# A change to a kernel

A Trainium2 kernel in raw Bass. Each change is traced through the code before it is run; then its result is given, and at the end why.

## The inputs

From the reference program:

~~~python
kernel_name = 'mk_recurrent_d1_jaxref_r8_6560c7'
~~~

The reference program's inputs, by name, type and shape:

~~~text
L0_attn_x: float32 [8, 512, 128]
L0_attn_Wq: float32 [8, 128, 128]
L0_attn_bq: float32 [8, 128]
L0_attn_Wk: float32 [8, 128, 128]
L0_attn_bk: float32 [8, 128]
L0_attn_Wv: float32 [8, 128, 128]
L0_attn_bv: float32 [8, 128]
L0_attn_Wo: float32 [8, 128, 128]
L0_attn_bo: float32 [8, 128]
L0_attn_g1: float32 [8, 128]
L0_attn_be1: float32 [8, 128]
L0_attn_g2: float32 [8, 128]
L0_attn_be2: float32 [8, 128]
L0_attn_W1: float32 [8, 128, 512]
L0_attn_c1: float32 [8, 512]
L0_attn_W2: float32 [8, 512, 128]
L0_attn_c2: float32 [8, 128]
L0_attn_gf: float32 [128]
L0_attn_bef: float32 [128]
L0_ffn_ln_g: float32 [128]
L0_ffn_ln_b: float32 [128]
L0_ffn_bn_g: float32 [128]
L0_ffn_bn_b: float32 [128]
L0_ffn_bn_mean: float32 [128]
L0_ffn_bn_var: float32 [128]
L0_ffn_Wr: float32 [128, 8]
L0_ffn_br: float32 [8]
L0_ffn_W_down: float32 [8, 128, 64]
L0_ffn_b_down: float32 [8, 64]
L0_ffn_W_up: float32 [8, 64, 128]
L0_ffn_b_up: float32 [8, 128]
~~~

## The kernel

This version passes the check below. Parts that the changes do not touch are left out, as marked.

~~~python
import concourse.bass as bass
from concourse import mybir
from contextlib import ExitStack
P = 128
EPS = 1e-5
DEN_EPS = 1e-6
def build(nc, x, Wq, bq, Wk, bk, Wv, bv, Wo, bo, g1, be1, g2, be2, W1, c1, W2, c2, gf, bef,
          ln_g, ln_b, bn_g, bn_b, bn_mean, bn_var, Wr, br, W_down, b_down, W_up, b_up, out):
    F32 = mybir.dt.float32
    F32R = mybir.dt.float32r
    I32 = mybir.dt.int32
    ALU = mybir.AluOpType
    ACT = mybir.ActivationFunctionType
    AX = mybir.AxisListType
    SEQS, S, D = x.shape
    L = Wq.shape[0]
    F = W1.shape[2]
    FC = F // P
    DH = D // 16
    UNITS = L * SEQS
    TT = S // P
# ... lines 22 to 26 left out
    with ExitStack() as ctx:
        def sb(name, shape, dt=F32):
            return ctx.enter_context(nc.sbuf_tensor(name, shape, dt))
        def ps(name, shape):
            return ctx.enter_context(nc.psum_tensor(name, shape, F32))
# ... lines 32 to 43 left out
        z_fm = sb("z_fm", [P, 2, S])
# ... lines 45 to 51 left out
        raw_att = sb("raw_att", [P, 3, D])
        raw_wo = sb("raw_wo", [P, D])
        raw_w1 = sb("raw_w1", [P, F])
        raw_w2 = sb("raw_w2", [P, FC, D])
        raw_g = sb("raw_g", [P, 2, D])
        bias_bc = sb("bias_bc", [P, 3 * D + F])
# ... lines 58 to 66 left out
        w_qk = sb("w_qk", [P, 2 * D])
# ... lines 68 to 71 left out
        w2_use = sb("w2_use", [P, FC, D])
# ... lines 73 to 77 left out
        k_e = sb("k_e", [P, TT, D])
        k_phi = sb("k_phi", [P, TT, D])
        q_e = sb("q_e", [P, TT, D])
        q_elu = sb("q_elu", [P, TT, D])
        q_ks = sb("q_ks", [P, TT, D])
        g_sb = sb("g_sb", [P, P])
        blk = sb("blk", [P, P])
        kvo = sb("kvo", [P, P])
        den = sb("den", [P, HT])
        den_e = sb("den_e", [P, HT])
        rden = sb("rden", [P, HT])
        q_nt = sb("q_nt", [P, TT, D])
        q_n = sb("q_n", [P, S])
        res_att = sb("res_att", [P, 2, TT, D])
        res_ffn = sb("res_ffn", [P, 2, TT, D])
        h1 = sb("h1", [P, TT, D])
        h2 = sb("h2", [P, 2, TT, D])
        z1_tm = sb("z1_tm", [P, TT, D])
        z1_hi = sb("z1_hi", [P, S], F32R)
        z1_lo = sb("z1_lo", [P, S], F32R)
        hid = sb("hid", [P, FC, S])
        st = sb("st", [P, 3 * TT, 6])
        mv = sb("mv", [P, 3 * TT, 2])
        ln_v = sb("ln_v", [P, 3 * TT])
# ... lines 102 to 109 stand in the diff
        down_ps = ps("down_ps", [P, TT, D])
# ... lines 111 to 124 stand in the diff
            fin_in last_c fin_c fin_n out_sent""".split()
        s = {n: sem(n) for n in names}
        fin_gated, y_ready, expert_in = ([sem(f"{n}{w}") for w in range(SEQS)]
                                         for n in ("fin_gated", "y_ready", "expert_in"))
        LOADS_A, LOADS_B = 8 * 16, 8 * 16
# ... lines 130 to 140 stand in the diff
        def load_b(sp, l):
            sp.dma_start(raw_wo[:, :], Wo[l]).then_inc(s["raw_b"], 16)
            sp.dma_start(raw_w2[:, :, :], W2[l].rearrange("(j p) n -> p j n", p=P)).then_inc(s["raw_b"], 16)
            sp.dma_start(raw_g[:, 1, :], row(g1, l, P)).then_inc(s["raw_b"], 16)
            sp.dma_start(raw_rows[:, R_BO, :], row(bo, l, P)).then_inc(s["raw_b"], 16)
            sp.dma_start(raw_rows[:, R_BE1, :], row(be1, l, P)).then_inc(s["raw_b"], 16)
            sp.dma_start(raw_rows[:, R_C2, :], row(c2, l, P)).then_inc(s["raw_b"], 16)
            sp.dma_start(raw_g[:, 0, :], row(g2, l - 1, P)).then_inc(s["raw_b"], 16)
            sp.dma_start(raw_rows[:, R_BE2P, :], row(be2, l - 1, P)).then_inc(s["raw_b"], 16)
        def dve_affines(dve, l):
            if not isinstance(l, int) or l > 0:
                dve.wait_ge(s["xa_ps"], l)
                dve.wait_ge(s["xf_ps"], l)
            nc.vector.tensor_scalar(lv[:, :], layer_vecs[:, l, :], 1.0, None, ALU.mult).then_inc(s["aff_s"], 1)
            dve.wait_ge(s["aff_s"], l * 3 + 1)
            nc.vector.tensor_scalar(aff_att[:, :], centre[:, :], lv[:, V_G2P:V_G2P + 1], lv[:, V_BE2P:V_BE2P + 1],
                                    ALU.mult, ALU.add).then_inc(s["aff_s"], 1)
            nc.vector.tensor_scalar(aff_ffn[:, :], centre[:, :], lv[:, V_G1:V_G1 + 1], lv[:, V_BE1:V_BE1 + 1],
                                    ALU.mult, ALU.add).then_inc(s["aff_s"], 1)
        def pe_fold_att(pe, l):
            pe.wait_ge(s["raw_a"], l * LOADS_A)
            pe.wait_ge(s["aff_s"], l * 3 + 3)
            nc.tensor.matmul(t_ps[:, 0:3 * D], aff_att[:, :], raw_att[:, :, :].rearrange("p a d -> p (a d)"),
                             start=True, stop=True).then_inc(s["xa_ps"], 1)
        def pe_fold_w1(pe, l):
            nc.tensor.matmul(t_ps[:, :], aff_ffn[:, :], raw_w1[:, :], start=True, stop=True).then_inc(s["xf_ps"], 1)
        def dve_fold_att(dve, l):
            dve.wait_ge(s["xa_ps"], l + 1)
            dve.wait_ge(s["wv_ready"], l)
            nc.vector.scalar_tensor_tensor(fold_att[:, :], bias_bc[:, 0:3 * D], 1.0 / D, t_ps[:, 0:3 * D],
                                           ALU.mult, ALU.add).then_inc(s["fold_a"], 1)
        def dve_fold_w1(dve, l):
            dve.wait_ge(s["xf_ps"], l + 1)
            dve.wait_ge(s["w1_split"], l * 2)
            nc.vector.scalar_tensor_tensor(fold_w1[:, :], bias_bc[:, 3 * D:3 * D + F], 1.0 / D, t_ps[:, :],
                                           ALU.mult, ALU.add).then_inc(s["fold_f"], 1)
        def act_w1_hi(act, l):
            act.wait_ge(s["fold_f"], l)
            act.wait_ge(s["up"], l * SEQS * FC)
# ... lines 180 to 184 left out
        def pe_fold_att_first(pe):
            pe.wait_ge(s["const_ready"], CONSTS_EARLY)
            pe.wait_ge(s["raw_a0"], 3 * 16)
            nc.tensor.matmul(up_ps[1][:, 0:3 * D], centre[:, :], raw_att[:, :, :].rearrange("p a d -> p (a d)"),
                             start=True, stop=False)
            pe.wait_ge(s["raw_b0"], 3 * 16)
            nc.tensor.matmul(up_ps[1][:, 0:3 * D], mean_f32[0:1, :], b_row[0:1, 0:3 * D],
                             start=False, stop=True).then_inc(s["xa_ps"], 1)
        def dve_fold_att_first(dve):
            dve.wait_ge(s["xa_ps"], 1)
            nc.vector.tensor_copy(w_qk[:, :], up_ps[1][:, 0:2 * D]).then_inc(s["qk_ready"], 1)
            nc.vector.tensor_copy(w_v[:, :], up_ps[1][:, 2 * D:3 * D]).then_inc(s["wv_ready"], 1)
        def pe_fold_w1_first(pe):
            pe.wait_ge(s["raw_w0"], 2 * 16)
            pe.wait_ge(s["aff_s"], 3)
            nc.tensor.matmul(up_ps[0][:, :], aff_ffn[:, :], raw_w1[:, :], start=True, stop=False)
            nc.tensor.matmul(up_ps[0][:, :], mean_f32[0:1, :], b_row[0:1, 3 * D:3 * D + F],
                             start=False, stop=True).then_inc(s["xf_ps"], 1)
        def dve_split_w1_first(dve):
            dve.wait_ge(s["xf_ps"], 1)
            nc.vector.tensor_copy(w1_hi[:, :], up_ps[0][:, :]).then_inc(s["w1_split"], 1)
            dve.wait_ge(s["w1_split"], 1)
            nc.vector.tensor_tensor(w1_lo[:, :], up_ps[0][:, :], w1_hi[:, :].bitcast(F32),
                                    ALU.subtract).then_inc(s["w1_split"], 1)
        def pool_rows(pool, l):
            if isinstance(l, int) and l == 0:
                pool.wait_ge(s["raw_r0"], 4 * 16)
            else:
                pool.wait_ge(s["raw_b"], l * LOADS_B)
            nc.gpsimd.tensor_tensor(row_sum[:, 0, :], raw_rows[:, R_BE2P, :], raw_rows[:, R_BO, :], ALU.add).then_inc(s["row_s"], 1)
            nc.gpsimd.tensor_tensor(row_sum[:, 1, :], raw_rows[:, R_BE1, :], raw_rows[:, R_C2, :], ALU.add).then_inc(s["row_s"], 1)
# ... lines 216 to 223 stand in the diff
            pool.wait_ge(s["kv_ps_s"], l * SEQS)
            pool.sem_inc(s["pool_waited"], 1)
            nc.gpsimd.tensor_copy(w_v[:, :], fold_att[:, 2 * D:3 * D]).then_inc(s["wv_ready"], 1)
        def pool_wo(pool, l):
            pool.wait_ge(s["kvo_ps_s"], l * SEQS)
            pool.sem_inc(s["pool_waited"], 1)
            nc.gpsimd.tensor_copy(w_o[:, :], raw_wo[:, :]).then_inc(s["wo_ready"], 1)
        def pool_att_rows(pool, l):
            pool.wait_ge(s["t2m"], l * SEQS)
            pool.sem_inc(s["pool_waited"], 1)
            nc.gpsimd.tensor_copy(g_att[:, :], raw_g[:, 0, :]).then_inc(s["gatt_ready"], 1)
            nc.gpsimd.tensor_tensor(att_row[:, :], row_sum[:, 0, :], raw_g[:, 0, :], ALU.subtract).then_inc(s["gatt_ready"], 1)
        def pool_ffn_rows(pool, l, in_use):
            if in_use:
                pool.wait_ge(s["t1m"], l * SEQS)
            pool.sem_inc(s["pool_waited"], 1)
            nc.gpsimd.tensor_copy(g_ffn[:, :], raw_g[:, 1, :]).then_inc(s["gffn_ready"], 1)
            nc.gpsimd.tensor_tensor(ffn_row[:, :], row_sum[:, 1, :], raw_g[:, 1, :], ALU.subtract).then_inc(s["gffn_ready"], 1)
        def pool_w2(pool, l, in_use):
            if in_use:
                pool.wait_ge(s["down"], l * SEQS)
# ... lines 245 to 279 left out
        group_of = {b: g for g, (b0, b1) in enumerate(STATS_GROUPS) for b in range(b0, b1)}
# ... lines 281 to 291 left out
        def act_rstd_x(act, g):
# ... lines 293 to 296 left out
            nc.scalar.activation(r_x[:, i0:i1], ln_x[:, i0:i1], ACT.Exp, scale=-0.5).then_inc(s["r_x_ready"], 1)
# ... lines 298 to 309 left out
        def act_xz(act, b):
            act.wait_ge(s["shift_x_s"], group_of[b] + 1)
            for t in range(TT):
                i = b * TT + t
                nc.scalar.activation(z_tm[:, b, t, :], x_tm[:, b, t, :], ACT.Identity, scale=r_x[:, i:i + 1],
# ... lines 315 to 320 left out
        def act_rstd_xn(act):
# ... lines 322 to 324 left out
            nc.scalar.activation(r_xn[:, :], ln_x[:, :], ACT.Exp, scale=-0.5).then_inc(s["r_xn_ready"], 1)
# ... lines 326 to 351 left out
        def pe_zf_transpose(pe, b):
            pe.wait_ge(s["zf"], zf_job(b) * TT + TT)
            for t in range(TT):
                last = nc.tensor.transpose(t_ps[:, t * P:(t + 1) * P], zf_tm[:, t, :], ident[:, :])
            last.then_inc(s["zf_ps"], 1)
        def act_zf_fm(act, b):
# ... lines 358 to 362 left out
            nc.scalar.activation(to, t_ps[:, :], ACT.Identity, scale=ffn_cols[:, C_LN_G:C_LN_G + 1],
# ... lines 364 to 367 left out
        def pe_ffn_cols(pe):
            pe.wait_ge(s["ffn_vec_in"], 6 * 16)
            nc.tensor.transpose(t_ps[:, 0:6], ffn_rows[0:6, :], ident[0:6, 0:6]).then_inc(s["ffn_cols_ps"], 1)
        def dve_cols(dve):
            dve.wait_ge(s["cols_ps"], 1)
            for i, (v, first, scale) in enumerate(((V_G1, 0, 1.0), (V_BE1, 0, 1.0 / D), (V_G2P, 1, 1.0), (V_BE2P, 1, 1.0 / D))):
                nc.vector.tensor_scalar(layer_vecs[:, first:first + L, v:v + 1],
                                        down_flat[:, i * L:(i + 1) * L].rearrange("p (v l) -> p l v", l=L), scale, None,
# ... lines 376 to 379 left out
        def dve_ffn_cols(dve):
            dve.wait_ge(s["ffn_cols_ps"], 1)
            nc.vector.tensor_copy(ffn_cols[:, 0:6], t_ps[:, 0:6]).then_inc(s["ffn_cols_ready"], 1)
        def act_bn_rstd(act):
# ... lines 384 to 386 left out
            nc.scalar.activation(bn_v[:, 1:2], bn_v[:, 0:1], ACT.Exp, scale=-0.5).then_inc(s["bn_rstd"], 1)
# ... lines 388 to 398 left out
        def pe_logits(pe):
            pe.wait_ge(s["bn_chain"], 3)
            pe.wait_ge(s["row_in"], 32)
            nc.tensor.matmul(t_ps[0:SEQS, 0:E], z_bn[:, :], wr_sb[:, :], start=True, stop=True).then_inc(s["logit_ps"], 1)
# ... lines 403 to 406 left out
        def pe_gate_bc(pe):
            pe.wait_ge(s["gate_diag"], 1)
            nc.tensor.matmul(t_ps[:, 0:SEQS], ones[0:SEQS, :], gate_d[:, :], start=True, stop=True).then_inc(s["gate_ps"], 1)
        def dve_logits(dve):
            lgs = s["logit"]
            dve.wait_ge(s["logit_ps"], 1)
            nc.vector.tensor_tensor(lg[:, :], t_ps[0:SEQS, 0:E], br_bc[:, :], ALU.add).then_inc(lgs, 1)
# ... lines 414 to 417 left out
        def dve_route(dve):
            lgs = s["logit"]
            dve.wait_ge(s["softmax_e"], 1)
            nc.vector.reciprocal(r_cols[:, 3:4], r_cols[:, 1:2]).then_inc(lgs, 1)
            dve.wait_ge(lgs, 4)
            nc.vector.tensor_scalar(lg_e[:, :], lg_e[:, :], r_cols[:, 3:4], None, ALU.mult).then_inc(lgs, 1)
            dve.wait_ge(lgs, 5)
            nc.vector.reduce_max(r_cols[:, 4:5], lg_e[:, :], AX.X).then_inc(lgs, 1)
            dve.wait_ge(lgs, 6)
            nc.vector.tensor_scalar(gate_d[:, :], ident[0:SEQS, 0:SEQS], r_cols[:, 4:5], None, ALU.mult).then_inc(s["gate_diag"], 1)
            nc.vector.tensor_scalar(lg[:, :], lg_e[:, :], r_cols[:, 4:5], None, ALU.is_equal).then_inc(lgs, 1)
            dve.wait_ge(lgs, 7)
            nc.vector.tensor_tensor(lg[:, :], lg[:, :], expert_m8[:, :], ALU.mult).then_inc(lgs, 1)
            dve.wait_ge(lgs, 8)
            nc.vector.tensor_reduce(r_cols[:, 5:6], lg[:, :], AX.X, ALU.min).then_inc(lgs, 1)
            dve.wait_ge(lgs, 9)
            nc.vector.tensor_scalar(expert_i[:, :], r_cols[:, 5:6], float(E), None, ALU.add).then_inc(s["routed"], 1)
        def dve_gate_bc(dve):
            dve.wait_ge(s["gate_ps"], 1)
            nc.vector.tensor_copy(gate_bc[:, :], t_ps[:, 0:SEQS]).then_inc(s["gate_bc_ready"], 1)
            nc.vector.tensor_scalar(half_gate[:, :], t_ps[:, 0:SEQS], 0.5, None, ALU.mult).then_inc(s["gate_bc_ready"], 1)
# ... lines 439 to 453 stand in the diff
            elif i == 2:
                pe.wait_ge(s["e_hid_s"], 2)
            elif i == 3:
                pe.wait_ge(s["gate_a"], 2)
            else:
                pe.wait_ge(s["e_hid_s"], i - 1)
            nc.tensor.matmul(e_down_bank[i][0:HID, :], ew_down[:, w, :], zf_fm[:, w, :], start=True, stop=True).then_inc(s["e_down"], 1)
        def act_expert_relu(act, i):
            w = EXPERTS[i]
            act.wait_ge(s["e_down"], i + 1)
            if i >= 2:
                act.wait_ge(s["e_up"], i - 1)
            nc.scalar.activation(e_hid[0:HID, i % 2, :], e_down_bank[i][0:HID, :], ACT.Relu,
                                 bias=eb_down[:, w:w + 1]).then_inc(s["e_hid_s"], 1)
        def pe_expert_up(pe, i):
            w = EXPERTS[i]
            pe.wait_ge(s["e_hid_s"], i + 1)
            if i == 0:
                pe.wait_ge(s["const_ready"], CONSTS)
                pe.wait_ge(s["h1_s"], UNITS)
            elif i == 2:
                pe.wait_ge(s["z1lo_s"], UNITS)
            elif i == 3:
                pe.wait_ge(s["gelu"], (UNITS - 1) * FC + 3)
            elif i == 4:
                pe.wait_ge(s["gelu"], (UNITS - 1) * FC + 2)
            elif i == 5:
                pe.wait_ge(s["gelu"], UNITS * FC)
# ... lines 482 to 485 left out
            for t in range(TT):
                last = nc.tensor.matmul(e_up_bank[i][:, t, :], e_hid[:, i % 2, t * P:(t + 1) * P], ew_up[:, w, :],
                                        start=True, stop=True)
            last.then_inc(s["e_up"], 1)
        def act_expert_tanh(act, i):
# ... lines 491 to 494 left out
            nc.scalar.activation(gate_tm[:, w, :, :], e_up_bank[i], ACT.Tanh,
                                 scale=half_gate[:, w:w + 1]).then_inc(s["gate_t"], 1)
        def dve_expert_gate(dve, i):
            w = EXPERTS[i]
            dve.wait_ge(s["gate_t"], i + 1)
            nc.vector.scalar_tensor_tensor(gate_tm[:, w, :, :], gate_tm[:, w, :, :], 1.0, e_up_bank[i],
                                           ALU.add, ALU.mult).then_inc(s["gate_a"], 1)
        def act_expert_silu(act, i):
            w = EXPERTS[i]
            act.wait_ge(s["e_up"], i + 1)
            nc.scalar.activation(gate_tm[:, w, :, :], e_up_bank[i], ACT.Silu,
                                 scale=gate_bc[:, w:w + 1]).then_inc(s["gated"], 1)
        def is_unit(u):
            return not isinstance(u, int) or 0 <= u < UNITS
        def is_final(u):
            return isinstance(u, int) and UNITS - SEQS <= u < UNITS
        def after_first(u):
            return not isinstance(u, int) or u > 0
        def is_layer(l):
            return not isinstance(l, int) or l < L
        def cols8(ln1, ln2, fin):
            used = [i for i, on in enumerate((ln1, ln2, fin)) if on]
            return slice(used[0] * TT, used[-1] * TT + TT)
        def tile(flat, t):
            return flat[:, t * P:(t + 1) * P]
        def z_ready(engine, u):
            if isinstance(u, int) and u < SEQS:
                engine.wait_ge(s["xz"], TT * (u + 1))
            else:
                engine.wait_ge(s["z2n"], TT * (u - SEQS + 1))
        def pe_state_transpose(pe, u, b):
            z_ready(pe, u)
# ... lines 527 to 547 stand in the diff
                pe.wait_ge(s["kvo_sb"], u)
            for t in range(TT):
                last = nc.tensor.matmul(G_PS, z_tm[:, b, t, :], k_phi[:, t, :], start=(t == 0), stop=(t == TT - 1))
            last.then_inc(s["g_ps_s"], 1)
        def pe_kv_ksum(pe, u):
            pe.wait_ge(s["g_sb_s"], u + 1)
            if after_first(u):
                pe.wait_ge(s["q_ks_s"], u)
            nc.tensor.matmul(KV_PS[:, 0, :], w_v[:, :], g_sb[:, :], start=True, stop=True)
            nc.tensor.matmul(KV_PS[:, 1, :], mean_f32[:, :], g_sb[:, :], start=True, stop=True).then_inc(s["kv_ps_s"], 1)
        def pe_kvo(pe, u):
            pe.wait_ge(s["blk_s"], u + 1)
            nc.tensor.matmul(KVO_PS, blk[:, :], w_o[:, :], start=True, stop=True).then_inc(s["kvo_ps_s"], 1)
        def pe_qn_transpose(pe, u):
            pe.wait_ge(s["qn"], u + 1)
            if is_unit(u - 2):
                pe.wait_ge(s["gelu"], (u - 2) * FC + 2)
            for t in range(TT):
                last = nc.tensor.transpose(tile(up_ps[1], t), q_nt[:, t, :], ident[:, :])
            last.then_inc(s["qn_ps"], 1)
        def pe_att(pe, u):
            pe.wait_ge(s["qn_fm"], u + 1)
            pe.wait_ge(s["kvo_sb"], u + 1)
            if after_first(u):
                pe.wait_ge(s["h1_s"], u)
            for t in range(TT):
                last = nc.tensor.matmul(att_ps[:, t, :], tile(q_n, t), kvo[:, :], start=True, stop=True)
            last.then_inc(s["att_done"], 1)
        def pe_z1_transpose(pe, u, state_copies):
            pe.wait_ge(s["z1n"], TT * (u + 1))
            pe.wait_ge(s["zfm"], state_copies)
# ... lines 579 to 585 stand in the diff
                if after_first(u):
                    pe.wait_ge(s["gelu"], u * FC)
            for j in chunks:
                if j == 1:
# ... lines 590 to 595 stand in the diff
                nc.tensor.matmul(up_bank[j], w_hi, z1_hi[:, :], start=True, stop=False)
                nc.tensor.matmul(up_bank[j], w_lo, z1_hi[:, :], start=False, stop=False)
                nc.tensor.matmul(up_bank[j], w_hi, z1_lo[:, :], start=False, stop=True).then_inc(s["up"], 1)
        def pe_down(pe, u, tiles):
            pe.wait_ge(s["gelu"], u * FC + FC)
            if after_first(u):
                pe.wait_ge(s["h2_s"], u)
            for t in tiles:
                for j in range(FC):
                    last = nc.tensor.matmul(down_ps[:, t, :], hid[:, j, t * P:(t + 1) * P], w2_use[:, j, :],
                                            start=(j == 0), stop=(j == FC - 1))
            if tiles[-1] == TT - 1:
                last.then_inc(s["down"], 1)
        def stages(l, b):
            p = l * SEQS + b
            return p, is_unit(p), is_unit(p - 1), is_unit(p - 2), is_unit(p - 3), is_unit(p + 1), is_unit(p + 2)
        ZF_TILES = {2: (0, 1), 6: (2, 3)}
        def in_layers(l, first, last):
            return first <= l <= last if isinstance(l, int) else True
        def pe_bank_job(pe, l, b, p):
            if isinstance(l, int) and l == 0 and b == 2:
                pe.wait_ge(s["zfm"], p + 2)
                pe_ffn_cols(pe)
                return s["ffn_cols_ready"], 1
            if isinstance(l, int) and l == 0 and b in (6, 7):
                w = 0 if b == 6 else SEQS - 1
                pe.wait_ge(s["zfm"], p + 2)
                pe_zf_transpose(pe, w)
                return s["zf_fm_s"], zf_job(w) + 1
            if in_layers(l, 1, L - 2) and b == SEQS - 1:
                pe.wait_ge(s["zfm"], p + 2)
                pe_zf_transpose(pe, l)
                return s["zf_fm_s"], zf_job(l) + 1
            if in_layers(l, 0, L - 2) and b == 4:
                pe.wait_ge(s["zfm"], p + 2)
                pe_fold_att(pe, l + 1)
                return s["fold_a"], l + 1
            if in_layers(l, 0, L - 2) and b == 5:
                pe.wait_ge(s["zfm"], p + 2)
                pe_fold_w1(pe, l + 1)
                return s["fold_f"], l + 1
            if isinstance(l, int) and l == L - 1 and b in (1, 3):
                pe.wait_ge(s["zfm"], p + 2)
                if b == 1:
                    pe_logits(pe)
                    return s["logit"], 1
                pe_gate_bc(pe)
                return s["gate_bc_ready"], 2
            return None
        def pe_period(pe, l, b, between=None):
            p, att, ln1, ffn, ln2, proj, state = stages(l, b)
            keys = p + 1 if att else UNITS
            if ffn:
                if b == 2:
                    pe.wait_ge(s["w1_split"], l * 2 + 2)
                pe_up(pe, p - 2, keys, (0,))
            if att:
                pe_kz(pe, p, b)
            if ffn:
                pe_up(pe, p - 2, keys, (1, 2, 3))
            if att:
                if b == 0:
                    pe.wait_ge(s["wv_ready"], l + 1)
                pe_kv_ksum(pe, p)
            read = pe_bank_job(pe, l, b, p)
# ... lines 661 to 668 stand in the diff
                if b == 2:
                    pe.wait_ge(s["w2_ready"], l + 1)
                pe_down(pe, p - 2, (0, 1))
            if att:
                if b == 0:
                    pe.wait_ge(s["wo_ready"], l + 1)
                pe_kvo(pe, p)
            if ffn:
                pe_down(pe, p - 2, (2,))
            if ln1:
                if read:
                    pe.wait_ge(*read)
                pe_z1_transpose(pe, p - 1, p + 2 if state or not isinstance(p, int) else UNITS)
            if att:
                pe_qn_transpose(pe, p)
            if ffn:
                pe_down(pe, p - 2, (3,))
            if att:
                pe_att(pe, p)
            if state:
                if ln1:
                    pe.wait_ge(s["z1lo_s"], p)
                pe_state_transpose(pe, p + 2, (b + 2) % SEQS)
        def act_gelu(act, u, chunks):
            if after_first(u):
                act.wait_ge(s["down"], u)
            for j in chunks:
                act.wait_ge(s["up"], u * FC + j + 1)
                nc.scalar.activation(hid[:, j, :], up_bank[j], ACT.Gelu).then_inc(s["gelu"], 1)
        def act_rstd(act, p, ln1, ln2, fin):
            c = cols8(ln1, ln2, fin)
            if ln1:
                act.wait_ge(s["mv1_s"], TT * p)
            if ln2:
                act.wait_ge(s["mv2_s"], TT * (p - 2))
            if fin:
                act.wait_ge(s["mv3_s"], TT * (p - 3 - UNITS + SEQS))
            if after_first(p - 1):
                act.wait_ge(s["rstd_s"], p - 1)
                if is_unit(p - 2):
                    act.wait_ge(s["shift_s"], p - 1)
            nc.scalar.activation(ln_v[:, c], mv[:, c, 1], ACT.Ln, bias=eps_col[:, :]).then_inc(s["lnv_s"], 1)
            act.wait_ge(s["lnv_s"], p)
            if is_unit(p - 4):
                act.wait_ge(s["z2n"], TT * (p - 3))
            if isinstance(p, int) and is_final(p - 5):
# ... lines 715 to 731 stand in the diff
            act.wait_ge(s["qn_ps"], u + 1)
            if after_first(u):
                act.wait_ge(s["att_done"], u)
            nc.scalar.activation(q_n[:, :], up_ps[1][:, :], ACT.Identity).then_inc(s["qn_fm"], 1)
        def act_z1_hi(act, u):
            act.wait_ge(s["t1_ps"], u + 1)
            if after_first(u):
                act.wait_ge(s["up"], u * FC)
                act.wait_ge(s["z1lo_s"], u)
            nc.scalar.activation(z1_hi[:, :], t_ps[:, :], ACT.Identity).then_inc(s["z1hi_s"], 1)
        def act_norm2(act, p, b):
            act.wait_ge(s["shift_s"], p)
            for t in range(TT):
                i = TT + t
                nc.scalar.activation(z_tm[:, b, t, :], h2[:, b % 2, t, :], ACT.Identity, scale=rstd[:, i:i + 1],
                                     bias=shift[:, i:i + 1]).then_inc(s["z2n"], 1)
# ... lines 748 to 755 stand in the diff
            fin = isinstance(p, int) and is_final(p - 4)
            if ffn:
                act_gelu(act, p - 2, range(FC))
                if b == 1 and in_layers(l, 1, L - 1):
                    act_w1_hi(act, l)
                nc.scalar.preload_act_table_set("natural_log_exp_and_others")
            if ln1 or ln2 or fin:
                act_rstd(act, p, ln1, ln2, fin)
            if proj:
                act_k_exp(act, p + 1)
            if in_layers(l, 1, L - 2) and b == SEQS - 1 and is_unit(p):
                act_zf_fm(act, l)
            if behind_keys:
                behind_keys()
            if proj:
                act_q_exp(act, p + 1)
            if ln1:
                act_z1_hi(act, p - 1)
            if att:
                act_qn_copy(act, p)
            if is_unit(p - 1):
# ... lines 777 to 783 left out
        def dve_h1(dve, u, half):
            dve.wait_ge(s["att_done"], u + 1)
            dve.wait_ge(s["t2m"], u + 1)
            if after_first(u):
                dve.wait_ge(s["z1n"], TT * u)
            nc.vector.tensor_tensor(h1[:, :, :], att_ps[:, :, :], res_att[:, half, :, :], ALU.add).then_inc(s["h1_s"], 1)
        def dve_h2(dve, u, b):
            dve.wait_ge(s["down"], u + 1)
            dve.wait_ge(s["t1m"], u + 1)
            if after_first(u) and after_first(u - 1):
# ... lines 794 to 804 left out
        def dve_shift(dve, p, ln1, ln2, fin):
# ... lines 806 to 809 left out
            if is_unit(p - 4):
                dve.wait_ge(s["z2n"], TT * (p - 3))
            nc.vector.tensor_scalar(shift[:, c], m_r[:, c], -1.0, 1.0, ALU.mult, ALU.add).then_inc(s["shift_s"], 1)
        def dve_norm1(dve, p, u):
            dve.wait_ge(s["shift_s"], p)
            if after_first(u):
# ... lines 816 to 820 left out
        def dve_z1_lo(dve, u):
            dve.wait_ge(s["z1hi_s"], u + 1)
            nc.vector.tensor_tensor(z1_lo[:, :], t_ps[:, :], z1_hi[:, :].bitcast(F32), ALU.subtract).then_inc(s["z1lo_s"], 1)
        def pool_res_att(pool, u, b):
            z_ready(pool, u)
            if after_first(u) and after_first(u - 1):
# ... lines 827 to 832 left out
        def pool_res_ffn(pool, u, b):
            if after_first(u) and after_first(u - 1):
# ... lines 835 to 841 left out
        def pool_period(pool, l, b):
            p = l * SEQS + b
            in_use = not isinstance(l, int) or l > 0
            if b == 0 and is_unit(p):
# ... lines 846 to 848 left out
            if is_unit(p):
                pool_res_att(pool, p, b)
            if b == 0 and is_unit(p) and in_use:
# ... lines 852 to 854 left out
            if b == 2 and is_unit(p):
# ... lines 856 to 858 left out
            if is_unit(p - 2):
                pool_res_ffn(pool, p - 2, (b - 2) % SEQS)
            if b == 0 and is_unit(p) and in_use:
                pool_wo(pool, l)
            if b == 2 and is_unit(p) and in_use:
# ... lines 864 to 869 left out
        def dve_blocks(dve, u):
            dve.wait_ge(s["kv_ps_s"], u + 1)
            if after_first(u):
# ... lines 873 to 877 left out
        def dve_q_ks(dve, u):
            dve.wait_ge(s["kv_ps_s"], u + 1)
            dve.wait_ge(s["q_elu_s"], u + 1)
            if after_first(u):
                dve.wait_ge(s["den_s"], u)
            nc.vector.scalar_tensor_tensor(q_ks[:, :, :], q_elu[:, :, :], 1.0, KV_PS[:, 1:2, :].to_broadcast([P, TT, D]),
                                           ALU.add, ALU.mult).then_inc(s["q_ks_s"], 1)
        def dve_den(dve, u):
            dve.wait_ge(s["q_ks_s"], u + 1)
            if after_first(u):
                dve.wait_ge(s["den_e_s"], u)
            nc.vector.tensor_reduce(den[:, :], q_ks[:, :, :].rearrange("p t (h d) -> p (t h) d", d=DH), AX.X,
                                    ALU.add).then_inc(s["den_s"], 1)
        def dve_rden(dve, u):
            dve.wait_ge(s["den_s"], u + 1)
            if after_first(u):
                dve.wait_ge(s["rden_s"], u)
            nc.vector.tensor_scalar(den_e[:, :], den[:, :], DEN_EPS, None, ALU.add).then_inc(s["den_e_s"], 1)
            dve.wait_ge(s["den_e_s"], u + 1)
            if after_first(u):
                dve.wait_ge(s["qn"], u)
            nc.vector.reciprocal(rden[:, :], den_e[:, :]).then_inc(s["rden_s"], 1)
        def dve_q_n(dve, u):
            dve.wait_ge(s["rden_s"], u + 1)
            if after_first(u):
                dve.wait_ge(s["qn_ps"], u)
            heads = "p t (h d) -> p (t h) d"
            nc.vector.scalar_tensor_tensor(q_nt[:, :, :].rearrange(heads, d=DH), q_elu[:, :, :].rearrange(heads, d=DH), 1.0,
                                           rden[:, :].unsqueeze(2).to_broadcast([P, HT, DH]),
                                           ALU.add, ALU.mult).then_inc(s["qn"], 1)
        def dve_k_floor(dve, u):
            dve.wait_ge(s["kexp"], u + 1)
            nc.vector.tensor_scalar(k_e[:, :, :], k_e[:, :, :], -1.0, 1.0, ALU.add, ALU.add).then_inc(s["tk"], 1)
        def dve_k_phi(dve, u):
# ... lines 912 to 924 stand in the diff
            dve.wait_ge(s["rstd_s"], p)
            if w == 0:
                dve.wait_ge(s["fin_in"], 4 * 16)
            else:
                dve.wait_ge(s["z2n"], TT * (FIRST_LAST + w))
            for t in range(TT):
                nc.vector.scalar_tensor_tensor(last_t[:, t, :], h2[:, w % 2, t, :], mv[:, TT + t, 0:1], fin_bc[:, 0, :],
                                               ALU.subtract, ALU.mult).then_inc(s["last_c"], 1)
            dve.wait_ge(s["last_c"], TT * (w + 1))
            for t in range(TT):
                nc.vector.scalar_tensor_tensor(z_tm[:, w, t, :], last_t[:, t, :], rstd[:, TT + t:TT + t + 1], fin_bc[:, 1, :],
                                               ALU.mult, ALU.add).then_inc(s["z2n"], 1)
        def dve_final_affine(dve, p, w):
            dve.wait_ge(s["rstd_s"], p)
            if w > 0:
                dve.wait_ge(s["fin_n"], TT * w)
            for t in range(TT):
                nc.vector.scalar_tensor_tensor(fin_t[:, t, :], z_tm[:, w, t, :], mv[:, 2 * TT + t, 0:1], fin_bc[:, 2, :],
                                               ALU.subtract, ALU.mult).then_inc(s["fin_c"], 1)
            dve.wait_ge(s["fin_c"], TT * (w + 1))
            for t in range(TT):
# ... lines 946 to 963 left out
        def dve_period(dve, l, b, early=None, between=None, gap=None):
# ... lines 965 to 997 left out
            last = isinstance(p, int) and is_final(p - 3)
            if ln1 or (ln2 and not last):
                dve_shift(dve, p, ln1, ln2 and not last, False)
# ... lines 1001 to 1009 left out
            if proj:
                dve_k_phi(dve, p + 1)
            if last:
                dve_last_affine(dve, p, p - 3 - FIRST_LAST)
            if ffn:
                dve_h2(dve, p - 2, b)
            if b == 1 and in_layers(l, 1, L - 1):
                dve_w1_lo(dve, l)
            if in_layers(l, 1, L - 2) and b in ZF_TILES and is_unit(p):
                dve_zf(dve, l, ZF_TILES[b])
            if proj:
                dve_q_elu(dve, p + 1)
            if fin:
                dve_final_affine(dve, p, w)
            if ffn:
                dve_stats_of(dve, h2[:, b % 2], TT, s["h2_s"], p - 1, "st2_s")
            if b == 3 and is_layer(l + 1):
                dve_affines(dve, l + 1)
        with nc.Block() as block:
            @block.sync
            def _(sp):
                def load_x(b0, b1):
# ... lines 1032 to 1038 stand in the diff
                sp.dma_start(raw_rows[:, R_C2, :], row(c2, 0, P)).then_inc(s["raw_r0"], 16)
                for i, v in enumerate((g1, be1, g2, be2)):
                    sp.dma_start(vec_rows[i * L:(i + 1) * L, :], v).then_inc(s["vec_in"], 16)
                sp.dma_start(b_row[:, 3 * D:3 * D + F], c1[0:1, :]).then_inc(s["raw_w0"], 16)
                load_x(2, 4)
                load_x(4, 6)
                sp.dma_start(raw_w2[:, :, :], W2[0].rearrange("(j p) n -> p j n", p=P)).then_inc(s["raw_w20"], 16)
                load_x(6, 8)
                for i, v in enumerate((ln_g, ln_b, bn_g, bn_b, bn_mean, bn_var)):
                    sp.dma_start(ffn_rows[i:i + 1, :], v.rearrange("(a n) -> a n", a=1)).then_inc(s["ffn_vec_in"], 16)
                sp.wait_ge(s["xa_ps"], 1)
                sp.wait_ge(s["xf_ps"], 1)
                load_a(sp, 1)
                sp.wait_ge(s["wo_ready"], 1)
                sp.wait_ge(s["w2_ready"], 1)
                load_b(sp, 1)
                sp.dma_start(wr_sb[:, :], Wr).then_inc(s["row_in"], 16)
                sp.dma_start(br_bc[:, :], br.rearrange("(a n) -> a n", a=1).to_broadcast([SEQS, E])).then_inc(s["row_in"], 16)
                for i, v in enumerate((g2, be2)):
                    sp.dma_start(fin_bc[:, i, :], row(v, L - 1, P)).then_inc(s["fin_in"], 16)
                for i, v in enumerate((gf, bef)):
                    sp.dma_start(fin_bc[:, 2 + i, :], v.rearrange("(a n) -> a n", a=1).to_broadcast([P, D])).then_inc(s["fin_in"], 16)
# ... lines 1061 to 1129 left out
            def _(pe):
# ... lines 1131 to 1140 left out
                        pe_period(pe, l, b)
                for b in range(SEQS):
                    pe_period(pe, L - 1, b)
                last = UNITS - 1
                pe_up(pe, last - 1, UNITS, range(FC))
                pe_expert_down(pe, 0)
                pe_expert_down(pe, 1)
                pe_down(pe, last - 1, (0, 1))
                pe_expert_up(pe, 0)
                pe_down(pe, last - 1, (2,))
                pe_z1_transpose(pe, last, UNITS)
                pe_expert_up(pe, 1)
                pe_down(pe, last - 1, (3,))
                pe_up(pe, last, UNITS, range(FC))
                pe_down(pe, last, range(TT))
                pe_expert_down(pe, 2)
                pe_expert_down(pe, 3)
                for i in range(2, SEQS):
                    pe_expert_up(pe, i)
                    if i + 2 < SEQS:
                        pe_expert_down(pe, i + 2)
# ... lines 1162 to 1168 stand in the diff
                act.dma_start(raw_g[:, 1, :], row(g1, 0, P)).then_inc(s["raw_r0"], 16)
                act.wait_ge(s["const_ready"], CONSTS_EARLY)
                act_rstd_x(act, 0)
                act_rstd_x(act, 1)
                act_state_copy(act, 0, 0)
                act_period(act, -1, SEQS - 1, None, lambda: act_rstd_x(act, 2))
                act_period(act, 0, 0, lambda: act_rstd_x(act, 3), lambda: act_xz(act, 2))
                act_period(act, 0, 1, None, lambda: act_xz(act, 3))
                def second(b, then):
                    act_xz(act, b)
                    then(act)
                act_period(act, 0, 2, None, lambda: second(4, lambda a: act_rstd_x(a, 4)))
                act_period(act, 0, 3, None, lambda: second(5, act_bn_rstd))
                act_period(act, 0, 4, None, lambda: second(6, act_rstd_xn))
                act_period(act, 0, 5, None, lambda: act_xz(act, 7))
                act_period(act, 0, 6, None, lambda: act_zf_fm(act, 0))
                act_period(act, 0, 7, None, lambda: act_zf_fm(act, SEQS - 1))
                with act.Fori(1, L - 1) as l:
                    for b in range(SEQS):
                        act_period(act, l, b)
                act_period(act, L - 1, 0)
# ... lines 1190 to 1193 left out
                p = UNITS
                act_gelu(act, p - 2, range(FC))
# ... lines 1196 to 1203 left out
                act_gelu(act, p - 1, range(FC))
# ... lines 1205 to 1221 left out
            def _(dve):
# ... lines 1223 to 1262 left out
                p, last = UNITS, UNITS - 1
                dve_h1(dve, last, last % 2)
# ... lines 1265 to 1270 left out
                dve_norm1(dve, p, last)
                dve_last_affine(dve, p, 5)
                dve_z1_lo(dve, last)
# ... lines 1274 to 1299 left out
NAMES = ("x", "Wq", "bq", "Wk", "bk", "Wv", "bv", "Wo", "bo", "g1", "be1", "g2", "be2", "W1", "c1", "W2", "c2",
# ... lines 1301 to 1317 left out
~~~

## The check

Each version is built for the chip and then run in the instruction-level simulator with its race detector on. The run must end, and the outputs must be finite and agree with the reference within bounds. A version can fail by a data race, a semaphore race, a deadlock, NaN or inf, wrong values, a read of memory that it has not written, or a refusal by the build. The simulator fills memory that was never written with NaN and refuses most reads of bytes that still belong to an earlier tile.

## Change 1, to the kernel above

~~~diff
--- before.py
+++ after.py
@@ -102,8 +102,8 @@
         rstd = sb("rstd", [P, 3 * TT])
         m_r = sb("m_r", [P, 3 * TT])
         shift = sb("shift", [P, 3 * TT])
-        q_ps = ps("q_ps", [P, TT, D])
-        k_ps = ps("k_ps", [P, TT, D])
+        kq_ps = ps("kq_ps", [P, TT, 2, D])
+        k_ps, q_ps = kq_ps[:, :, 0, :], kq_ps[:, :, 1, :]
         small_ps = ps("small_ps", [P, 4, P])
         G_PS, KV_PS, KVO_PS = small_ps[:, 0, :], small_ps[:, 1:3, :], small_ps[:, 3, :]
         up_ps = [ps(f"up_ps{i}", [P, S]) for i in range(2)]
@@ -111,14 +111,14 @@
         att_ps = ps("att_ps", [P, TT, D])
         t_ps = ps("t_ps", [P, S])
         down_flat = down_ps[:, :, :].rearrange("p t d -> p (t d)")
-        q_flat = q_ps[:, :, :].rearrange("p t d -> p (t d)")
+        kq_bank = tuple(kq_ps[:, 2 * i:2 * i + 2, :, :].rearrange("p t w d -> p (t w d)") for i in range(2))
         names = """const_ready raw_a0 raw_b0 raw_w0 raw_r0 raw_wo0 raw_w20 vec_in ffn_vec_in row_in cols_ps cols_ready lv_ready ffn_cols_ps ffn_cols_ready
             bn_stats stats ln_x_s r_x_ready r_x_sq v_xn_ready r_xn_ready r_f_ready mr_x_s shift_x_s
             xz ln_xn_s zf zf_ps zf_fm_s bn_ln bn_rstd bn_chain logit_ps logit softmax_e gate_diag
             gate_ps gate_bc_ready routed e_down e_hid_s e_up gate_t gate_a gated
             raw_a raw_b aff_s xa_ps xf_ps fold_a fold_f w1_split dve_waited pool_waited
             row_s qk_ready wv_ready wo_ready gatt_ready gffn_ready w2_ready
-            t2_ps zfm kproj krel kexp tk kphi qproj qrel qexp q_elu_s
+            t2_ps zfm kqproj krel kexp tk kphi qrel qexp q_elu_s
             g_ps_s g_sb_s kv_ps_s blk_s kvo_ps_s kvo_sb q_ks_s den_s den_e_s rden_s qn qn_ps qn_fm
             t2a t2m t1a t1m att_done h1_s st1_s mv1_s h2_s st2_s mv2_s st3_s mv3_s lnv_s rstd_s mr_s shift_s
             z1n t1_ps z1hi_s z1lo_s up gelu down z2n
@@ -130,11 +130,11 @@
         def row(v, l, n):
             return v[slice(l, l + 1) if isinstance(l, int) else bass.ds(l, 1), :].to_broadcast([n, v.shape[1]])
         def load_a(sp, l):
-            sp.dma_start(raw_att[:, 0, :], Wq[l]).then_inc(s["raw_a"], 16)
-            sp.dma_start(raw_att[:, 1, :], Wk[l]).then_inc(s["raw_a"], 16)
+            sp.dma_start(raw_att[:, 0, :], Wk[l]).then_inc(s["raw_a"], 16)
+            sp.dma_start(raw_att[:, 1, :], Wq[l]).then_inc(s["raw_a"], 16)
             sp.dma_start(raw_att[:, 2, :], Wv[l]).then_inc(s["raw_a"], 16)
-            sp.dma_start(bias_bc[:, 0:D], row(bq, l, P)).then_inc(s["raw_a"], 16)
-            sp.dma_start(bias_bc[:, D:2 * D], row(bk, l, P)).then_inc(s["raw_a"], 16)
+            sp.dma_start(bias_bc[:, 0:D], row(bk, l, P)).then_inc(s["raw_a"], 16)
+            sp.dma_start(bias_bc[:, D:2 * D], row(bq, l, P)).then_inc(s["raw_a"], 16)
             sp.dma_start(bias_bc[:, 2 * D:3 * D], row(bv, l, P)).then_inc(s["raw_a"], 16)
             sp.dma_start(bias_bc[:, 3 * D:3 * D + F], row(c1, l, P)).then_inc(s["raw_a"], 16)
             sp.dma_start(raw_w1[:, :], W1[l]).then_inc(s["raw_a"], 16)
@@ -216,8 +216,7 @@
             pool.wait_ge(s["row_s"], l * 2 + 2)
         def pool_qk(pool, l):
             pool.wait_ge(s["fold_a"], l)
-            pool.wait_ge(s["qproj"], l * SEQS)
-            pool.wait_ge(s["kproj"], l * SEQS)
+            pool.wait_ge(s["kqproj"], l * SEQS)
             pool.sem_inc(s["pool_waited"], 1)
             nc.gpsimd.tensor_copy(w_qk[:, :], fold_att[:, 0:2 * D]).then_inc(s["qk_ready"], 1)
         def pool_wv(pool, l):
@@ -439,15 +438,16 @@
         EXPERTS = tuple(reversed(range(SEQS)))
         TANH = 2
         small_flat = small_ps[:, :, :].rearrange("p a b -> p (a b)")
-        e_down_bank = (q_flat, small_flat, small_flat, q_flat, small_flat, q_flat, small_flat, q_flat)
+        e_down_bank = (kq_bank[0], small_flat, small_flat, kq_bank[0], small_flat, kq_bank[0], small_flat, kq_bank[0])
         def by_tile(bank):
             return bank.rearrange("p (t d) -> p t d", d=D)
-        e_up_bank = (att_ps[:, :, :], q_ps[:, :, :], by_tile(t_ps[:, :]), k_ps[:, :, :], by_tile(up_ps[1][:, :]),
+        e_up_bank = (att_ps[:, :, :], by_tile(kq_bank[0]), by_tile(t_ps[:, :]), by_tile(kq_bank[1]), by_tile(up_ps[1][:, :]),
                      by_tile(up_ps[0][:, :]), att_ps[:, :, :], by_tile(t_ps[:, :]))
         def pe_expert_down(pe, i):
             w = EXPERTS[i]
             pe.wait_ge(expert_in[w], 64)
             if i == 0:
+                pe.wait_ge(s["kphi"], UNITS)
                 pe.wait_ge(s["q_elu_s"], UNITS)
             elif i == 1:
                 pe.wait_ge(s["kvo_sb"], UNITS)
@@ -527,21 +527,17 @@
             for t in range(TT):
                 last = nc.tensor.transpose(t_ps[:, t * P:(t + 1) * P], z_tm[:, b, t, :], ident[:, :])
             last.then_inc(s["t2_ps"], 1)
-        def pe_k(pe, u, b):
+        def pe_kq(pe, u, b):
             pe.wait_ge(s["zfm"], u + 1)
             if after_first(u):
                 pe.wait_ge(s["kphi"], u)
-            if is_unit(u - 3):
-                pe.wait_ge(s["gelu"], (u - 3) * FC + 3)
-            for t in range(TT):
-                last = nc.tensor.matmul(k_ps[:, t, :], z_fm[:, b % 2, t * P:(t + 1) * P], w_qk[:, D:2 * D], start=True, stop=True)
-            last.then_inc(s["kproj"], 1)
-        def pe_q(pe, u, b):
-            if after_first(u):
                 pe.wait_ge(s["q_elu_s"], u)
             for t in range(TT):
-                last = nc.tensor.matmul(q_ps[:, t, :], z_fm[:, b % 2, t * P:(t + 1) * P], w_qk[:, 0:D], start=True, stop=True)
-            last.then_inc(s["qproj"], 1)
+                if t == 2 and is_unit(u - 3):
+                    pe.wait_ge(s["gelu"], (u - 3) * FC + 3)
+                last = nc.tensor.matmul(kq_ps[:, t, :, :].rearrange("p w d -> p (w d)"), z_fm[:, b % 2, t * P:(t + 1) * P],
+                                        w_qk[:, :], start=True, stop=True)
+            last.then_inc(s["kqproj"], 1)
         def pe_kz(pe, u, b):
             pe.wait_ge(s["kphi"], u + 1)
             if after_first(u):
@@ -579,7 +575,7 @@
             for t in range(TT):
                 last = nc.tensor.transpose(t_ps[:, t * P:(t + 1) * P], z1_tm[:, t, :], ident[:, :])
             last.then_inc(s["t1_ps"], 1)
-        up_bank = (up_ps[0][:, :], up_ps[1][:, :], k_ps[:, :, :].rearrange("p t d -> p (t d)"), up_ps[0][:, :])
+        up_bank = (up_ps[0][:, :], up_ps[1][:, :], kq_bank[1], up_ps[0][:, :])
         def pe_up(pe, u, keys, chunks):
             if chunks[0] == 0:
                 pe.wait_ge(s["z1lo_s"], u + 1)
@@ -590,6 +586,7 @@
                     pe.wait_ge(s["qn_fm"], min(u + 2, UNITS) if isinstance(u, int) else u + 2)
                 if j == 2:
                     pe.wait_ge(s["kphi"], keys)
+                    pe.wait_ge(s["q_elu_s"], keys)
                 if j == 3:
                     pe.wait_ge(s["gelu"], u * FC + 1)
                 w_hi, w_lo = w1_hi[:, j * P:(j + 1) * P], w1_lo[:, j * P:(j + 1) * P]
@@ -661,8 +658,7 @@
             if proj:
                 if b == SEQS - 1:
                     pe.wait_ge(s["qk_ready"], l + 2)
-                pe_k(pe, p + 1, b + 1)
-                pe_q(pe, p + 1, b + 1)
+                pe_kq(pe, p + 1, b + 1)
             if between:
                 between()
             if ffn:
@@ -715,17 +711,17 @@
                 act.wait_ge(s["fin_n"], TT * (p - 4 - UNITS + SEQS))
             nc.scalar.activation(rstd[:, c], ln_v[:, c], ACT.Exp, scale=-0.5).then_inc(s["rstd_s"], 1)
         def act_k_exp(act, u):
-            act.wait_ge(s["kproj"], u + 1)
+            act.wait_ge(s["kqproj"], u + 1)
             if after_first(u):
                 act.wait_ge(s["kphi"], u)
-            nc.scalar.activation(k_e[:, :, :], k_ps[:, :, :], ACT.Relu, scale=-1.0).then_inc(s["krel"], 1)
+            nc.scalar.activation(k_e[:, :, :], k_ps, ACT.Relu, scale=-1.0).then_inc(s["krel"], 1)
             act.wait_ge(s["krel"], u + 1)
             nc.scalar.activation(k_e[:, :, :], k_e[:, :, :], ACT.Exp, scale=-1.0).then_inc(s["kexp"], 1)
         def act_q_exp(act, u):
-            act.wait_ge(s["qproj"], u + 1)
+            act.wait_ge(s["kqproj"], u + 1)
             if after_first(u):
                 act.wait_ge(s["q_elu_s"], u)
-            nc.scalar.activation(q_e[:, :, :], q_ps[:, :, :], ACT.Relu, scale=-1.0).then_inc(s["qrel"], 1)
+            nc.scalar.activation(q_e[:, :, :], q_ps, ACT.Relu, scale=-1.0).then_inc(s["qrel"], 1)
             act.wait_ge(s["qrel"], u + 1)
             nc.scalar.activation(q_e[:, :, :], q_e[:, :, :], ACT.Exp, scale=-1.0).then_inc(s["qexp"], 1)
         def act_qn_copy(act, u):
@@ -748,8 +744,7 @@
         def act_state_copy(act, u, b):
             act.wait_ge(s["t2_ps"], u + 1)
             if after_first(u) and after_first(u - 1):
-                act.wait_ge(s["qproj"], u - 1)
-                act.wait_ge(s["kproj"], u - 1)
+                act.wait_ge(s["kqproj"], u - 1)
             nc.scalar.activation(z_fm[:, b % 2, :], t_ps[:, :], ACT.Identity).then_inc(s["zfm"], 1)
         def act_period(act, l, b, between=None, behind_keys=None):
             p, att, ln1, ffn, ln2, proj, state = stages(l, b)
@@ -912,13 +907,13 @@
             dve.wait_ge(s["tk"], u + 1)
             if after_first(u):
                 dve.wait_ge(s["g_ps_s"], u)
-            nc.vector.scalar_tensor_tensor(k_phi[:, :, :], k_ps[:, :, :], 1.0, k_e[:, :, :],
+            nc.vector.scalar_tensor_tensor(k_phi[:, :, :], k_ps, 1.0, k_e[:, :, :],
                                            ALU.add, ALU.max).then_inc(s["kphi"], 1)
         def dve_q_elu(dve, u):
             dve.wait_ge(s["qexp"], u + 1)
             if after_first(u):
                 dve.wait_ge(s["qn"], u)
-            nc.vector.scalar_tensor_tensor(q_elu[:, :, :], q_e[:, :, :], -1.0, q_ps[:, :, :],
+            nc.vector.scalar_tensor_tensor(q_elu[:, :, :], q_e[:, :, :], -1.0, q_ps,
                                            ALU.add, ALU.max).then_inc(s["q_elu_s"], 1)
         FIRST_LAST = UNITS - SEQS
         def dve_last_affine(dve, p, w):
@@ -1032,7 +1027,7 @@
                     sp.dma_start(x_tm[:, b0:b1, :, :], x_dram[:, b0:b1]).then_inc(x_in[b0], 16)
                 load_x(0, 1)
                 load_x(1, 2)
-                for i, v in enumerate((bq, bk, bv)):
+                for i, v in enumerate((bk, bq, bv)):
                     sp.dma_start(b_row[:, i * D:(i + 1) * D], v[0:1, :]).then_inc(s["raw_b0"], 16)
                 sp.dma_start(raw_rows[:, R_BO, :], row(bo, 0, P)).then_inc(s["raw_r0"], 16)
                 sp.dma_start(raw_rows[:, R_BE1, :], row(be1, 0, P)).then_inc(s["raw_r0"], 16)
@@ -1162,7 +1157,7 @@
             @block.scalar
             def _(act):
                 for i, v in enumerate((Wk, Wq, Wv)):
-                    act.dma_start(raw_att[:, (1, 0, 2)[i], :], v[0]).then_inc(s["raw_a0"], 16)
+                    act.dma_start(raw_att[:, i, :], v[0]).then_inc(s["raw_a0"], 16)
                 nc.scalar.preload_act_table_set("natural_log_exp_and_others")
                 act.dma_start(raw_wo[:, :], Wo[0]).then_inc(s["raw_wo0"], 16)
                 act.dma_start(raw_w1[:, :], W1[0]).then_inc(s["raw_w0"], 16)
~~~

### Trace

1. The hunks in order.
- `q_ps`, `k_ps` become one PSUM tensor `kq_ps` [P, TT, 2, D]; `k_ps` and `q_ps` are strided views of it.
- `q_flat` is replaced by `kq_bank[0]` (tiles 0, 1) and `kq_bank[1]` (tiles 2, 3).
- `kproj`, `qproj` become `kqproj`.
- `load_a`: Wk, bk go to slot 0, Wq, bq to slot 1.
- `pool_qk` waits on `kqproj`.
- `e_down_bank`, `e_up_bank` use `kq_bank`; `pe_expert_down(0)` gains a `kphi` wait.
- `pe_k`, `pe_q` become `pe_kq`; the `gelu` wait moves to `t == 2`.
- `up_bank[2]` is `kq_bank[1]`.
- `pe_up`, `j == 2`: added `q_elu_s` wait.
- `pe_period` calls `pe_kq`.
- `act_k_exp`, `act_q_exp`, `act_state_copy` wait on `kqproj`; the first two read the views.
- `dve_k_phi`, `dve_q_elu` read the views.
- Layer 0 loads: `b_row` in order bk, bq, bv; `raw_att[:, i, :]` in order Wk, Wq, Wv.

2. Shapes. `w_v` is the stationary operand against `g_sb` [P, P], so D = 128. `ZF_TILES` and `pe_down` name tiles 0 to 3, so TT = 4 and S = 512. `pe_up` chunks 0 to 3 give FC = 4. `kq_ps` holds 4 × 2 × 128 × 4 = 4096 bytes per partition, the same two banks as before. PSUM total: kq 2, small 1, up 2, down 1, att 1, t 1 = 8 banks. `kq_ps` is the first PSUM tensor in the printed order. Tile t occupies bytes 1024t to 1024t + 1023, so tiles 0, 1 lie in its first bank and tiles 2, 3 in its second.

3. Legality of the merged matmul. Output is 256 fp32 columns at byte 0, 1024, 2048 or 3072, each inside one bank. Each has `start=True, stop=True`; the Trainium skill, page "PSUM — Partial Sum Buffer", says such a start clears written-bits over the bank but leaves data, so tile 1 does not harm tile 0. The rearranges "(w d)" and "(t w d)" merge contiguous dims. The views have partition dim 0, step 256 over t and a unit run of 128; each vector instruction still has one PSUM input.

4. Column order. Output column block w = 0 comes from `w_qk[:, 0:D]` and is read as `k_ps`. Layer 0: `raw_att[:, 0]` = Wk, `b_row[0:D]` = bk, folded into `up_ps[1][:, 0:3 * D]`, copied as `w_qk[:, :]` from columns 0 to 2D. Later layers: `load_a` gives Wk and bk in slot 0, `fold_att[:, 0:2 * D]` goes to `w_qk`. Slot 2 stays V. Weights and biases agree in both paths.

5. `kqproj` counts. One increment per unit, on the last matmul; matmuls complete in program order on TensorE, so `kqproj` = u + 1 means unit u is whole. `act_k_exp(u)` and `act_q_exp(u)` need u + 1. `pool_qk(l)` needs 8l: units 0 to 8l − 1 have finished with `w_qk`. `act_state_copy(u)` needs u − 1: unit u − 2, the last reader of that `z_fm` half. The prologue lines of the PE block are left out; the diff touches no `pe_k` call there, so unit 0 goes through `pe_period`.

6. Overwrite by `pe_kq(u)`. It waits `kphi` ≥ u and `q_elu_s` ≥ u. `kphi` follows `tk`, `kexp`, `krel`, so ScalarE's k read of unit u − 1 is over; `q_elu_s` follows `qexp`, `qrel`, covering its q read. The second bank also carries up chunk 2 of unit u − 3, written earlier in the same period p = u − 1. The wait at `t == 2` is `gelu` ≥ 4(u − 3) + 3: u = 3 gives 3, u = 10 gives 31, the third gelu of that unit, which reads `up_bank[2]`. Tiles 0, 1 go to the first bank while that gelu reads the second, so these are different banks.

7. The added wait in `pe_up`. In period p, `keys` = p + 1, so `q_elu_s` ≥ p + 1 asks for `dve_q_elu(p)`, issued in DVE period p − 1. Can it depend on later PE work? It needs `qexp` ≥ p + 1 (ACT period p − 1) and `qn` ≥ p. Ahead of it on VectorE stands `dve_h2(p − 3)` with `down` ≥ p − 2, from PE period p − 1. No cycle appears in printed lines; lines 965 to 997 and 1001 to 1009 are left out. In the tail `keys` = UNITS equals the total number of `q_elu_s` increments.

8. Expert phase. Down 0 writes `kq_bank[0]` after `kphi` and `q_elu_s` reach UNITS. Up 1 writes `kq_bank[0]` after `e_hid_s` ≥ 2, when relu 0 has read it. Down 3 waits `gate_a` ≥ 2, the last reader of up 1. Downs 5 and 7 wait `e_hid_s` ≥ 4 and 6. Up 3 writes `kq_bank[1]` after `gelu` ≥ 4(UNITS − 1) + 3. The roles of old `q_ps` and `k_ps` map one to one onto the two banks here.

9. Readers of different engines inside one unit. Before the change k and q each had a bank, and on each bank the VectorE read followed the ScalarE read by a semaphore chain. Now both `k_ps` and `q_ps` cover t = 0 to 3, so each touches both banks on all 128 partitions. Is ScalarE's q read ordered against VectorE's k read?
- ScalarE: `activation(q_e, q_ps, ACT.Relu)` waits only `kqproj` ≥ u + 1 and `q_elu_s` ≥ u.
- VectorE: `scalar_tensor_tensor(k_phi, k_ps, ...)` waits `tk` ≥ u + 1 and `g_ps_s` ≥ u.
- u = 0: `kqproj` = 1, ACT runs k relu, k exp (`kexp` = 1), then goes straight to `act_q_exp(0)`, which has no further wait. DVE gets `tk` = 1 and starts `dve_k_phi(0)`. Neither waits on the other.
- u = 10: `q_elu_s` ≥ 10 is unit 9's; the `kphi` wait in `act_k_exp` is ≥ 10, also unit 9's. `qrel` and `qexp` are awaited on VectorE only in `dve_q_elu`, which stands after `dve_k_phi`.
- Last unit: same waits.
Between the two on ACT stand only `act_zf_fm` and `behind_keys()`, at some periods; most periods have neither. On DVE, lines 1001 to 1009 before `dve_k_phi` are left out; a wait there on `qrel` is not shown by any printed line. The columns are disjoint and both accesses are reads, but the same PSUM page states that a ScalarE read with a VectorE read on one bank and quadrant raises the collision error, at disjoint columns too, and warns to guard by bank, not by address. The two reads are unordered on the same banks.

10. The other pair: `dve_q_elu(u)` against ScalarE's next k read. `act_k_exp(u + 1)` needs `kqproj` ≥ u + 2, which follows `q_elu_s` ≥ u + 1 in `pe_kq`. That wait orders them. The gelu read of `kq_bank[1]` follows `pe_up`'s two waits at `keys`.

11. Weighing. Layout, counts and write-after-read orders hold, and no deadlock shows. One fault remains, present at unit 0: the relu read of `q_ps` on ScalarE and the `k_phi` read of `k_ps` on VectorE share both banks of `kq_ps` with no semaphore between them. The doubt is whether the left-out DVE lines order them or the detector lets read with read pass. The forecast is a PSUM bank conflict reported as a data race.

Verdict before the run: it fails with a data race (chance of passing: 30 in 100).

### Result

The version failed with a data race.

~~~text
PsumBankConflict: PSUM bank conflict (core 0): DVE READ(kq_ps) and the earlier Activation READ(kq_ps) both use PSUM bank 0, partitions 0-31, and nothing orders them: the earlier instruction is Activation instruction #16 and engine DVE is only synchronized with Activation instructions through #13.
Prior Instruction I-3138 : ACT Activation wait:S[kqproj]>=1 out=[dt.float32@q_e_set:[[512, 128], [1, 512]]] in=[dt.float32@kq_ps_set+128:[[1024, 128], [256, 4], [1, 128]], 0, -1, 0] func=ActivationFunctionType.Relu  update:S[qrel]++1
Current Instruction I-4457 : DVE TensorScalarPtr wait:S[tk]>=1 out=[dt.float32@k_phi_set:[[512, 128], [1, 512]]] in=[dt.float32@kq_ps_set:[[1024, 128], [256, 4], [1, 128]], 1, dt.float32@k_e_set:[[512, 128], [1, 512]]] op0=AluOpType.add reverse0=False op1=AluOpType.max reverse1=False apply_transpose=False is_tensor_scalar_addr=False is_scalar_tensor_tensor=True is_tensor_tensor_scan=False negate_second_output=False  update:S[kphi]++1
  Fil
~~~

## Trying a fix

Step 9 found this. Activation instruction #16, I-3138, is unit 0's q Relu; I-4457 is `dve_k_phi(0)`, whose `tk` >= 1 covers Activation only through #13. The q Relu must precede k Exp, avoiding a new VectorE wait behind `behind_keys()`. The printed message ends cut.

~~~diff
--- before.py
+++ after.py
@@ -716,11 +716,11 @@
                 act.wait_ge(s["kphi"], u)
             nc.scalar.activation(k_e[:, :, :], k_ps, ACT.Relu, scale=-1.0).then_inc(s["krel"], 1)
+            if after_first(u):
+                act.wait_ge(s["q_elu_s"], u)
+            nc.scalar.activation(q_e[:, :, :], q_ps, ACT.Relu, scale=-1.0).then_inc(s["qrel"], 1)
             act.wait_ge(s["krel"], u + 1)
+            act.wait_ge(s["qrel"], u + 1)
             nc.scalar.activation(k_e[:, :, :], k_e[:, :, :], ACT.Exp, scale=-1.0).then_inc(s["kexp"], 1)
         def act_q_exp(act, u):
-            act.wait_ge(s["kqproj"], u + 1)
-            if after_first(u):
-                act.wait_ge(s["q_elu_s"], u)
-            nc.scalar.activation(q_e[:, :, :], q_ps, ACT.Relu, scale=-1.0).then_inc(s["qrel"], 1)
             act.wait_ge(s["qrel"], u + 1)
             nc.scalar.activation(q_e[:, :, :], q_e[:, :, :], ACT.Exp, scale=-1.0).then_inc(s["qexp"], 1)
~~~

Now `kexp` follows `qrel`, so the existing `kexp`, `tk` chain orders both ScalarE bank reads before `k_phi`. The moved `q_elu_s` wait is already met once `kqproj` reaches u + 1, because `pe_kq` took it first; no new cycle is expected. `qrel` still rises once per unit and no space is added. The main risk is another bank fault or a wait cycle in left-out lines, hidden by the first failure. A pass is more likely. Chance of passing: 84 in 100.

The patched version passed the check.

The run confirms that the check finds no conflict left between these reads, and that the moved wait brings no deadlock in the simulator; the patched version was not run on a chip. The patch cures the fault, since `kexp` now follows the completed q Relu on ScalarE. It gives up the freedom of the k Exp and of `dve_k_floor`, neither of which reads PSUM, to run before the q Relu. The merged projection stays whole.

## Why change 1 failed

The rule: two engines on one bank × quadrant must be ordered, reads against reads and disjoint columns included. The check enforces it, and the Trainium skill, page "PSUM — Partial Sum Buffer", states it; the two agree. In the original kernel the same waits sufficed because `k_ps` and `q_ps` had separate banks. By that page, a chip on which the reads overlap raises `PSUM_COLLISION` and the readers mostly get wrong data.

The trace in hindsight. Step 9 decided it, naming the reported pair at u = 0 and the read-against-read rule. Two clauses of step 9, on `dve_q_elu` and on u = 0, are false. VectorE does not await `qrel` in `dve_q_elu`: that function waits on `qexp`, which follows `qrel` on ScalarE. And at u = 0 ScalarE does not go straight to `act_q_exp(0)`, because `act_period(act, -1, SEQS - 1, None, lambda: act_rstd_x(act, 2))` runs `act_rstd_x` as `behind_keys` between the k Exp and the q Relu. The pair stays unordered all the same, so the conclusion of step 9 stands. Step 9 rested on left-out DVE lines 1001 to 1009; the message shows that they do not order VectorE behind the q Relu at u = 0, and that the detector refuses read with read, which settles both doubts of step 11. Step 2's placement of both views in a shared bank is confirmed for bank 0. Step 5 (PE prologue) and step 7 (left-out DVE lines) also rested on unprinted code; the patched version keeps those lines and runs to the end in the simulator.

To carry over. When two PSUM tensors are merged or interleaved so that their views share banks, list every TensorE, ScalarE and VectorE access to each view and check that a semaphore orders each cross-engine pair per bank × quadrant, reads at disjoint columns included.
